# A change to a kernel

A Trainium2 kernel in raw Bass. Each change is traced through the code before it is run; then its result is given, and at the end why.

## The inputs

From the reference program:

~~~python
kernel_name = 'mk_prb_d4_jaxref_r8_6cdce6'
~~~

The reference program's inputs, by name, type and shape:

~~~text
L0_attn_x: float32 [2, 512, 256]
L0_attn_q_kernel: float32 [256, 256]
L0_attn_k_kernel: float32 [256, 64]
L0_attn_v_kernel: float32 [256, 64]
L0_attn_out_kernel: float32 [256, 256]
L0_ffn_router_w: float32 [256, 8]
L0_ffn_w1: float32 [8, 256, 512]
L0_ffn_v1: float32 [8, 256, 512]
L0_ffn_w2: float32 [8, 512, 256]
L1_attn_wq: float32 [256, 256]
L1_attn_bq: float32 [256]
L1_attn_wk: float32 [256, 256]
L1_attn_bk: float32 [256]
L1_attn_wv: float32 [256, 256]
L1_attn_bv: float32 [256]
L1_attn_wo: float32 [256, 256]
L1_attn_bo: float32 [256]
L1_ffn_SU_ug: float32 [256]
L1_ffn_SU_dp: float32 [1024]
L1_ffn_Wscale_ug: float32 [2048]
L1_ffn_Wscale_dp: float32 [256]
L1_ffn_W_up: float32 [1024, 256]
L1_ffn_W_gate: float32 [1024, 256]
L1_ffn_W_down: float32 [256, 1024]
L2_attn_Wq: float32 [256, 256]
L2_attn_bq: float32 [256]
L2_attn_Wk: float32 [256, 256]
L2_attn_bk: float32 [256]
L2_attn_Wv: float32 [256, 256]
L2_attn_bv: float32 [256]
L2_attn_Wo: float32 [256, 256]
L2_attn_bo: float32 [256]
L2_ffn_Wg: float32 [8, 256]
L2_ffn_W1: float32 [8, 128, 256]
L2_ffn_W2: float32 [8, 256, 128]
L2_ffn_W3: float32 [8, 128, 256]
L2_ffn_bias: float32 [8]
L3_attn_W_qkvz: float32 [256, 12288]
L3_attn_W_ba: float32 [256, 64]
L3_attn_conv_kernel: float32 [4, 1, 8192]
L3_attn_A_log: float32 [32]
L3_attn_dt_bias: float32 [32]
L3_attn_norm_weight: float32 [128]
L3_attn_W_out: float32 [4096, 256]
L3_ffn_lut: float32 [16]
L3_ffn_gate_idx: int32 [688, 256]
L3_ffn_up_idx: int32 [688, 256]
L3_ffn_down_idx: int32 [256, 688]
~~~

## The kernel

This version passes the check below. Parts that the changes do not touch are left out, as marked.

~~~python
from contextlib import ExitStack
import numpy as np
import concourse.bass as bass
from concourse import mybir
F32 = mybir.dt.float32
I32 = mybir.dt.int32
U32 = mybir.dt.uint32
ALU = mybir.AluOpType
ACT = mybir.ActivationFunctionType
AX = mybir.AxisListType
P = 128
B, T, C = 2, 512, 256
# ... lines 13 to 15 left out
NH, HD = 16, 16
HP = 32
HG = P // HP
NG = NH // HG
BANK = 512
class Stage:
    stale = []
    def __init__(self, nc, name):
        self.nc, self.name, self.ctx, self.sem_ctx, self.sems = nc, name, ExitStack(), ExitStack(), []
# ... lines 25 to 37 left out
    def buf(self, name, shape, dtype=F32):
        return self.ctx.enter_context(self.nc.sbuf_tensor(f"{self.name}_{name}", shape, dtype))
    def sem(self, name):
        self.sems.append(self.sem_ctx.enter_context(self.nc.semaphore(f"{self.name}_{name}")))
        return self.sems[-1]
def layer_norm(nc, name, ps, x, xn, mean_of, ident, ahead=None):
    with Stage(nc, name) as s:
# ... lines 45 to 52 left out
        with nc.Block() as block:
# ... lines 54 to 100 left out
            def _(act):
# ... lines 102 to 108 left out
                for b in range(B):
                    of = slice(b * ST, (b + 1) * ST)
                    act.wait_ge(var_ready, b + 1)
                    act.activation(rstd[:, of], ps[:, B + b, of], ACT.Sqrt,
                                   bias=eps[:, 0:1]).then_inc(std_ready, 1)
# ... lines 114 to 118 left out
    def __init__(self, s, d, weights, first, entries, buf=None):
        self.weights, self.first, self.d = weights, first, d
        buf = buf or s.buf
# ... lines 122 to 151 left out
        self.bias = s.buf("expert_bias", [P, E_ALL])
# ... lines 153 to 336 left out
def rope_and_experts(nc, whole, ps, d, x, xn, ident, looked_up):
    with Stage(nc, "a0") as s:
# ... lines 339 to 341 left out
        XS = 4
# ... lines 343 to 412 left out
        with nc.Block() as block:
# ... lines 414 to 457 left out
            def _(pe):
# ... lines 459 to 541 left out
                def gate(i, e):
                    pe.wait_ge(xt_ready, i + 1)
                    if i < E_ALL:
                        pe.wait_ge(w_loaded[i], 3 * 16)
                    if i >= 2:
                        pe.wait_ge(silu_ready, i - 1)
                    up(i, e, 0, H1, h_psum)
# ... lines 549 to 646 left out
            def _(act):
                def take_std(r):
# ... lines 649 to 651 left out
                    act.activation(rstd[:, r, :], ps[:, RMS_BANK[r], 0:ST], ACT.Sqrt, bias=eps[:, 0:1],
                                   scale=1.0 / C).then_inc(std_ready, 1)
                for t in range(NT):
                    kind, b, g = tile(t)
                    act.wait_ge(proj_ready, t + 1)
                    act.activation(qk[:, b * NG + g, kind, :], ps[:, t % 3, :], ACT.Copy).then_inc(raw_ready, 1)
# ... lines 658 to 667 left out
                for n in range(HG * GROUPS):
# ... lines 669 to 671 left out
                    act.activation(probs[:, n % PROBS, :], ps[:, score_bank[n], :], ACT.Exp,
                                   scale=HD ** -0.5).then_inc(probs_ready, 1)
                def take_x(i):
# ... lines 675 to 677 left out
                    act.activation(xt[:, i % 2, :, :].rearrange("p k t -> p (k t)"),
                                   ps[:, XT, 0:C], ACT.Copy).then_inc(xt_ready, 1)
# ... lines 680 to 684 left out
                def take_gated(i):
# ... lines 686 to 688 left out
                    act.activation(gt[:, i % 2, :, :].rearrange("p f t -> p (f t)"), ps[:, GT, :],
                                   ACT.Copy).then_inc(gt_ready, 1)
                def take_y(i):
# ... lines 692 to 694 left out
                    act.activation(y[:, i % 2, :], ps[:, Y + i % 2, 0:C], ACT.Copy,
                                   scale=xs[:, i % XS, C:C + 1]).then_inc(y_ready, 1)
# ... lines 697 to 707 left out
            def _(pool):
# ... lines 709 to 717 left out
                def turn_by_cos(t):
# ... lines 719 to 722 left out
                    pool.tensor_tensor(by_cos[:, t % 2, :], qk[:, b * NG + g, kind, :],
                                       turned[:, 0, t // NG, :], ALU.mult).then_inc(cos_done, 1)
# ... lines 725 to 745 left out
            def _(dve):
# ... lines 747 to 763 left out
                def turn_tables(r):
# ... lines 765 to 767 left out
                    for c in range(2):
                        dve.tensor_tensor(turned[:, c, r, :], rope[:, c, :], ps[:, RMS_BANK[r], :],
                                          ALU.mult).then_inc(turned_ready, 1)
                def turn_by_sin(t):
# ... lines 772 to 776 left out
                    dve.tensor_tensor(by_sin[:, t % 2, :], ps[:, SWAP_BANK + t % 2, :],
                                      turned[:, 1, t // NG, :], ALU.mult).then_inc(sin_done, 1)
# ... lines 779 to 794 left out
                def weigh_heads(i):
# ... lines 796 to 798 left out
                    dve.tensor_tensor(heads[:, i, :], mixed[:, i % 2, :], recip[:, i % 2, :],
                                      ALU.mult).then_inc(heads_ready, 1)
# ... lines 801 to 804 left out
                def gate(i):
                    dve.wait_ge(up_psum, i + 1)
                    dve.wait_ge(silu_ready, i + 1)
                    if i >= 2:
                        dve.wait_ge(gt_psum, i - 1)
                    dve.tensor_tensor(gated[:, i % 2, :], act_h[:, i % 2, :], ps[:, H3 + i % 2, :],
                                      ALU.mult).then_inc(gated_ready, 1)
# ... lines 812 to 832 left out
def alibi_attention(nc, ps, d, x, xn, norm, then):
    with Stage(nc, "a1") as s:
# ... lines 835 to 885 left out
        with nc.Block() as block:
# ... lines 887 to 1022 left out
            def _(act):
                def take_q(i):
                    act.wait_ge(q_psum, i + 1)
                    act.activation(q_all[:, i, :], ps[:, Q_BANK, :], ACT.Identity,
                                   bias=side[:, i % NG:i % NG + 1]).then_inc(q_ready, 1)
                def take_k(i):
                    act.wait_ge(k_psum, i + 1)
                    act.activation(k_all[:, i, :], ps[:, K_BANK, :], ACT.Identity,
                                   bias=bk[:, i % NG:i % NG + 1]).then_inc(k_taken, 1)
                def take_top(i):
# ... lines 1033 to 1035 left out
                    act.activation(top_rows[:, i % 2, :], ps[:, Q_BANK, :], ACT.Copy).then_inc(top_taken, 1)
                def take_v(t):
# ... lines 1038 to 1040 left out
                    act.activation(values[:, 2 * t:2 * t + 2, :, 0:HD],
                                   ps[:, K_BANK, :].rearrange("p (t h e) -> p t h e", t=2, h=NH),
                                   ACT.Copy).then_inc(v_taken, 1)
# ... lines 1044 to 1055 left out
                def copy_mixed(i):
# ... lines 1057 to 1059 left out
                    act.activation(mixed[:, i % 2, :], ps[:, Q_BANK + i % 2, :], ACT.Copy).then_inc(mixed_ready, 1)
                for n in range(ALL_UNITS):
# ... lines 1062 to 1065 left out
                    act.activation(probs[:, n % RING, :, 0:(ST - kt) * P], ps[:, banks(ALL_UNITS + n), 0:(ST - kt) * P],
                                   ACT.Exp, scale=HD ** -0.5).then_inc(probs_ready, 1)
# ... lines 1068 to 1071 left out
            def _(pool):
# ... lines 1073 to 1098 left out
                for i in range(NI):
                    pool.wait_ge(mixed_ready, i + 1)
                    pool.wait_ge(recip_ready, ST * (i + 1))
                    pool.tensor_tensor(heads[:, i, :], mixed[:, i % 2, :], recip[:, i % 2, :],
                                       ALU.mult).then_inc(heads_ready, 1)
# ... lines 1104 to 1148 left out
def linear_and_experts(nc, whole, ps, d, x, xn, ident, norm):
    with Stage(nc, "a2") as s:
        w = s.buf("w", [P, 3, KC, C])
        wo, bias, bo = s.buf("wo", [P, KC, C]), s.buf("bias", [P, 3, KC]), s.buf("bo", [P, KC])
# ... lines 1153 to 1156 left out
        def load(sp):
            route.load_first(sp)
            sp.dma_start(w[:, :, :, :], d["a2_w"].rearrange("q (k p) n -> p q k n", p=P)).then_inc(loaded, 16)
            sp.dma_start(bias[:, :, :], d["a2_bias"]).then_inc(loaded, 16)
# ... lines 1161 to 1194 left out
        with nc.Block() as block:
# ... lines 1196 to 1312 left out
            def _(act):
# ... lines 1314 to 1318 left out
                for t in range(NT):
# ... lines 1320 to 1322 left out
                    if kind == 2:
                        act.activation(val[:, m * B + b, :], at, ACT.Identity,
                                       bias=bias[:, kind, m:m + 1]).then_inc(val_ready, 1)
                        continue
                    act.activation(expo[:, n, :], at, ACT.Exp, bias=bias[:, kind, m:m + 1]).then_inc(exp_ready, 1)
                    act.activation(relu[:, n, :], at, ACT.Relu, bias=bias[:, kind, m:m + 1]).then_inc(relu_ready, 1)
                    n += 1
                def take_x(i):
# ... lines 1331 to 1333 left out
                    act.activation(xt[:, i % DEEP, :, :].rearrange("p k t -> p (k t)"), ps[:, XT[i % 2], 0:C],
                                   ACT.Copy).then_inc(xt_ready, 1)
# ... lines 1336 to 1340 left out
                def take_y(i):
# ... lines 1342 to 1344 left out
                    act.activation(y[:, i % YS, :], ps[:, Y[i % 2], 0:C], ACT.Copy,
                                   scale=xs[:, i, C:C + 1]).then_inc(y_ready, 1)
# ... lines 1347 to 1365 left out
            def _(dve):
# ... lines 1367 to 1378 left out
                for n in range(KC * B):
                    dve.wait_ge(phi_ready, n + 1)
                    dve.wait_ge(val_ready, n + 1)
                    dve.tensor_tensor(val[:, n, :], expo[:, n, :], val[:, n, :], ALU.mult).then_inc(kv_ready, 1)
                for n in range(KC * B):
                    dve.wait_ge(kv_ready, n + 1)
                    dve.tensor_tensor_scan(total[:, n, :], ones[:, :], val[:, n, :], 0.0,
                                           ALU.mult, ALU.add).then_inc(total_ready, 1)
                for n in range(KC * B):
                    phi(KC * B + n)
                for b in range(B):
                    for m in range(KC):
# ... lines 1391 to 1393 left out
                        dve.scalar_tensor_tensor(total[:, n, :], expo[:, KC * B + n, :], HD ** -0.5,
                                                 total[:, n, :], ALU.mult, ALU.mult).then_inc(ctx_ready, 1)
# ... lines 1396 to 1401 left out
                def gate(i):
                    dve.wait_ge(silu_ready, i + 1)
                    if i >= DEEP:
                        dve.wait_ge(gt_psum, i - DEEP + 1)
                    dve.tensor_tensor(gated[:, i % DEEP, :], act_h[:, i % 2, :], ps[:, H[i % 2], FF:2 * FF],
                                      ALU.mult).then_inc(gated_ready, 1)
# ... lines 1408 to 1434 left out
        self.gate, self.up = s.buf("w_gate", [P, KC, self.INTER]), s.buf("w_up", [P, KC, self.INTER])
# ... lines 1436 to 1460 left out
def hadamard_layer(nc, s, ps, d, x, xn, looked_up, weights):
# ... lines 1462 to 1478 left out
    with nc.Block() as block:
# ... lines 1480 to 1520 left out
        def _(act):
            for q in range(4):
                act.wait_ge(w_psum, q + 1)
                act.activation(w_down[:, 2 * q:2 * q + 2, :].rearrange("p f n -> p (f n)"), ps[:, 4 + q, :],
                               ACT.Copy, scale=1.0 / 32).then_inc(w_ready, 1)
            for n in range(KC * B):
                act.wait_ge(xh_psum, n + 1)
                act.activation(xh[:, n // B, n % B * T:(n % B + 1) * T], ps[:, n, :], ACT.Copy,
                               scale=1.0 / 16).then_inc(xh_ready, 1)
            act.wait_ge(small, 6 * 16)
            for t in range(TILES):
                act.wait_ge(up_ready, t + 1)
                act.activation(act_h[:, t % 2, :], ps[:, t % 2, :], ACT.Silu,
                               scale=sc_gate[:, t // B:t // B + 1]).then_inc(silu_ready, 1)
        @block.vector
        def _(dve):
            dve.wait_ge(small, 6 * 16)
            dve.tensor_tensor(sc_both[:, :], sc_up[:, :], su_dp[:, :], ALU.mult).then_inc(both_ready, 1)
            for k in range(KC):
                dve.tensor_scalar(signed[:, k, :], xn[:, k, :], su_ug[:, k:k + 1], None,
                                  ALU.mult).then_inc(signed_ready, 1)
# ... lines 1542 to 1546 left out
            for t in range(TILES):
# ... lines 1548 to 1551 left out
                dve.scalar_tensor_tensor(gated[:, t % 4, :], ps[:, 2 + t % 2, :], sc_both[:, f:f + 1],
                                         act_h[:, t % 2, :], ALU.mult, ALU.mult).then_inc(gated_ready, 1)
                for n in (2 * t, 2 * t + 1):
                    look.unit(dve, n, n, LUT // 2 + n // 4)
            for b in range(B):
                dve.wait_ge(down_done, TILES - B + b + 1)
                for m in range(KC):
                    part = x[:, m, b * T:(b + 1) * T]
                    dve.scalar_tensor_tensor(part, ps[:, 4 + b * KC + m, :], sc_dp[:, m:m + 1], part,
                                             ALU.mult, ALU.add).then_inc(added, 1)
KH, VPK = 16, 2
VH = KH * VPK
TAPS = 4
CH = T // P
PR = B * VPK
def delta_and_looked_up(nc, ps, d, x, xn, norm, looked_up):
    K_G, K_NBETA, K_BETA, K_NEG, K_LEFT, K_END, K_GC = range(7)
# ... lines 1569 to 1571 left out
    F_TILES = WF * B
    W = CH * KH
    SB = 16
# ... lines 1575 to 1580 stand in the diff
    g_dram = nc.dram_tensor("a3_g_dram", (TT * VH, P), F32).ap()
    with Stage(nc, "a3") as s:
        w_ba, dt_bias, a_log = s.buf("w_ba", [P, KC, 2 * VH]), s.buf("dt_bias", [P, VH]), s.buf("a_log", [P, VH])
# ... lines 1584 to 1592 left out
        w_qkv, w_z = s.buf("w_qkv", [P, KC, 4 * P]), s.buf("w_z", [P, KC, VPK * P])
        w_out = s.buf("w_out", [P, VPK, C])
# ... lines 1595 to 1620 left out
        zs = s.buf("zs", [P, 2, TT, VPK * P])
        low, decay, grown = (s.buf(n, [P, PR, P]) for n in ("low", "decay", "grown"))
        gc_turned, gc_rows = s.buf("gc_turned", [P, 2, P]), s.buf("gc_rows", [P, 2, PR, P])
        v0, v0_off = s.buf("v0", [P, 3, PR, P]), s.buf("v0_off", [P, 3, PR, HP])
# ... lines 1625 to 1631 stand in the diff
        xf, sq, xnorm, out_t = (s.buf(n, [P, PR, P]) for n in ("xf", "sq", "xnorm", "out_t"))
        sums, var, rstd = s.buf("sums", [P, PR]), s.buf("var", [P, PR]), s.buf("rstd", [P, PR])
        act_h = [of[:, :, :].rearrange("p r t -> p (r t)") for of in (sq, out_t)]
# ... lines 1635 to 1638 left out
        def sems(*names):
            return [s.sem(n) for n in names]
        (filled,) = sems("filled")
        (filled_raw, cleared) = sems("filled_raw", "cleared")
        (ba_ready, g_act, g_step, sums_ready, gates_ready) = sems(
            "ba_ready", "g_act", "g_step", "sums_ready", "gates_ready")
        (proj_ready, raw_ready, conv_step, conv_ready, qkv_ready, z_ready, zs_ready) = sems(
            "proj_ready", "raw_ready", "conv_step", "conv_ready", "qkv_ready", "z_ready", "zs_ready")
        (kq_ready, vrow_psum, krow_psum, low_ready, decay_ready, grown_ready) = sems(
            "kq_ready", "vrow_psum", "krow_psum", "low_ready", "decay_ready", "grown_ready")
        (gc_psum, gc_turned_ready, gc_stored) = sems("gc_psum", "gc_turned_ready", "gc_stored")
        gc_loaded = sems("gc_loaded0", "gc_loaded1")
        (at_ready, v0_ready, qg_ready, vrow_ready, krow_ready) = sems(
            "at_ready", "v0_ready", "qg_ready", "vrow_ready", "krow_ready")
        (v0_stored, off_loaded, l_loaded, sub_step, sub_done, t_stored, t_loaded, widened) = sems(
            "v0_stored", "off_loaded", "l_loaded", "sub_step", "sub_done", "t_stored", "t_loaded", "widened")
        (wa_psum, wa_ready, a_psum, za_ready, tb_ready, wb_psum, wb_ready, b_psum) = sems(
            "wa_psum", "wa_ready", "a_psum", "za_ready", "tb_ready", "wb_psum", "wb_ready", "b_psum")
        (zh_ready, th_ready, wc_psum, wc_ready, c_psum, inv_ready) = sems(
            "zh_ready", "th_ready", "wc_psum", "wc_ready", "c_psum", "inv_ready")
        (ks_psum, rest_ready, x_psum, vnew_ready, o_psum, ds_psum, state_ready) = sems(
            "ks_psum", "rest_ready", "x_psum", "vnew_ready", "o_psum", "ds_psum", "state_ready")
# ... lines 1661 to 1666 stand in the diff
        SMALL = 13
        BG, BK, BT, BO, BW, BZ, BH, BR = range(8)
        PROJ = (BW, BZ, BH)
# ... lines 1670 to 1676 left out
        def bank(n):
            return ps[:, n, :].rearrange("p (r t) -> p r t", r=PR)
        def narrow(n):
            return ps[:, n, 0:PR * HP].rearrange("p (r t) -> p r t", r=PR)
        def upper(n):
            return ps[:, n, PR * P // 2:].rearrange("p (r t) -> p r t", r=PR)
        def lower(n):
            return ps[:, n, 0:PR * P // 2].rearrange("p (r t) -> p r t", r=PR)
        def gate(kind, w, r):
            tt, vh = r // VPK * CH + w % CH, w // CH * VPK + r % VPK
            return gates[:, kind * TT + tt, vh:vh + 1]
# ... lines 1688 to 1706 left out
        with nc.Block() as block:
            @block.sync
            def _(sp):
                def load_gates(w):
# ... lines 1711 to 1714 left out
                    rows = g_dram.rearrange("(b c n) t -> c b n t", b=B, c=CH)[c, :, VPK * h:VPK * (h + 1), :]
                    sp.dma_start(gc_rows[:, w % 2, :, :].rearrange("p (b v) t -> p b v t", b=B),
                                 rows.partition_broadcast(P)).then_inc(gc_loaded[w % 2], 16)
                def spread(w):
                    sp.wait_ge(v0_ready, PR * (w + 1))
                    sp.dma_start(v_dram[w % 2, 0:P * PR * P].rearrange("(p r c) -> p r c", p=P, r=PR),
                                 v0[:, w % 3, :, :]).then_inc(v0_stored, 16)
                    if w >= 1:
                        sp.wait_ge(off_loaded, 64 * w)
                    for k in range(4):
                        of = slice(k * HP, k * HP + SB)
                        sp.dma_start(v0_off[of, w % 3, :, SB:],
                                     v0[of, w % 3, :, k * HP + SB:(k + 1) * HP]).then_inc(off_loaded, 16)
# ... lines 1728 to 1782 left out
            def _(pe):
# ... lines 1784 to 1801 left out
                def part(w, n):
# ... lines 1803 to 1805 left out
                    if n % 2 == 0:
                        at = bg_parts.index(parts[n])
                        if at:
# ... lines 1809 to 1814 stand in the diff
                    g, t = parts[n]
                    if t < 8:
                        project(g, t, (BG, BK)[n % 2])
                    else:
                        project_z(g, t - 8, (BG, BK)[n % 2])
                def make_scores(w):
                    before = parts_of(w - 3)
                    if before:
# ... lines 1823 to 1828 stand in the diff
                    for b in range(B):
                        mm = pe.matmul(bank(BK)[:, 2 * b:2 * b + 2, :], chunk(w, 1, b),
                                       qkv[:, w // CH % 2, 0:2, b, w % CH * P:(w % CH + 1) * P],
                                       start=True, stop=True)
                    mm.then_inc(kq_ready, 1)
                def turn_values(w):
# ... lines 1835 to 1838 left out
                    for r in range(PR):
                        mm = pe.transpose(bank(BT)[:, r, :], chunk(w, 2 + r % VPK, r // VPK), ident[:, :])
# ... lines 1841 to 1846 left out
                def join_a(w):
# ... lines 1848 to 1851 left out
                    for r in range(PR):
                        for q in Q4:
                            mm = pe.matmul(narrow(BW)[q, r, :], v0_off[q, w % 3, r, :], t_wide[q, 1, r, :],
                                           start=True, stop=True)
                    mm.then_inc(wa_psum, 1)
                def close_a(w):
                    pe.wait_ge(wa_ready, w + 1)
# ... lines 1859 to 1864 stand in the diff
                    for r in range(PR):
                        for k in range(3):
                            q, at_col = Q4[k], Q4[k % 2]
                            mm = pe.matmul(lower(BH)[q, r, at_col], t_wide[q, 0, r, :], wa[q, r, :],
                                           start=True, stop=True)
                    mm.then_inc(a_psum, 1)
                def join_b(w):
                    pe.wait_ge(tb_ready, w + 1)
                    for r in range(PR):
                        for k in (0, 2):
                            mm = pe.matmul(narrow(BW)[Q4[k + 1], r, :], v0[Q4[k], w % 3, r, Q4[k + 1]],
                                           tb[Q4[k], r, :], start=True, stop=True)
                    mm.then_inc(wb_psum, 1)
                def close_b(w):
                    pe.wait_ge(wb_ready, w + 1)
                    pe.wait_ge(za_ready, w + 1)
                    for r in range(PR):
                        for k in (0, 2):
                            pe.matmul(bank(BZ)[Q4[k], r, Q4[k + 1]], wb[Q4[k + 1], r, :], za[Q4[k + 1], r, :],
                                      start=True, stop=True)
                        mm = pe.matmul(lower(BH)[Q4[1], r, Q4[0]], za[Q4[1], r, :], wb[Q4[1], r, :],
                                       start=True, stop=True)
# ... lines 1887 to 1901 stand in the diff
                    if w >= 2:
                        pe.wait_ge(ot_ready, w - 1)
# ... lines 1904 to 1906 left out
                    for b in range(B):
                        mm = pe.matmul(bank(BR)[:, VPK * b:VPK * (b + 1), :], chunk(w, 1, b),
                                       state[:, VPK * b:VPK * (b + 1), :], start=True, stop=True)
                    mm.then_inc(ks_psum, 1)
                def solve(w):
                    if w % CH == 0:
# ... lines 1913 to 1918 stand in the diff
                        mm = pe.matmul(bank(BR)[:, r, :], inv[:, w % 2, r, :], right, start=True, stop=True)
                    mm.then_inc(x_psum, 1)
# ... lines 1921 to 1953 left out
                def project_out(w):
# ... lines 1955 to 1961 left out
                    for m in range(KC):
                        for v in range(VPK):
                            mm = pe.matmul(bank(BO)[:, B * m:B * (m + 1), :], w_out[:, v, m * P:(m + 1) * P],
                                           out_t[:, v::VPK, :], start=v == 0, stop=v == VPK - 1)
# ... lines 1966 to 2096 left out
            def _(act):
                def copy_raw(g, t, of):
# ... lines 2099 to 2102 left out
                    act.activation(raw[:, mt, b, TAPS - 1:], ps[:, of, :], ACT.Copy).then_inc(raw_ready, 1)
# ... lines 2104 to 2111 left out
                def part(w, n):
                    parts = parts_of(w)
                    if n < len(parts):
                        g, t = parts[n]
                        if t < 8:
# ... lines 2117 to 2122 stand in the diff
                def grow(w):
                    act.wait_ge(gc_loaded[w % 2], 16 * (w // 2 + 1))
                    if w >= 1:
                        act.wait_ge(qg_ready, w)
                    act.activation(grown[:, :, :], gc_rows[:, w % 2, :, :], ACT.Exp).then_inc(grown_ready, 1)
                def make_values(w):
                    act.wait_ge(vrow_psum, w + 1)
                    act.activation(v_row[:, w % 4, :, :], bank(BT), ACT.Copy).then_inc(vrow_ready, 1)
                def make_keys(w):
                    act.wait_ge(krow_psum, w + 1)
                    for r in range(PR):
                        act.activation(k_row[:, w % 4, r, :], bank(BT)[:, r // VPK, :], ACT.Copy,
                                       scale=gate(K_LEFT, w, r)).then_inc(krow_ready, 1)
                def copy_tb(w):
                    act.wait_ge(a_psum, w + 1)
                    act.activation(tb[0:3 * HP, :, :], lower(BH)[0:3 * HP, :, 0:HP], ACT.Copy).then_inc(tb_ready, 1)
                def copy_wb(w):
                    act.wait_ge(wb_psum, w + 1)
# ... lines 2141 to 2153 stand in the diff
                        act.activation(v_new[:, r, :], bank(BR)[:, r, :], ACT.Copy,
                                       scale=gate(K_BETA, w, r)).then_inc(vnew_ready, 1)
                def square(w):
# ... lines 2157 to 2162 left out
                def copy_out(w):
# ... lines 2164 to 2166 left out
                    act.activation(out_t[:, :, :], bank(BR), ACT.Copy, scale=nw[:, 0:1]).then_inc(ot_ready, 1)
# ... lines 2168 to 2173 left out
                act.activation(a_log[:, :], a_log[:, :], ACT.Exp).then_inc(g_act, 1)
# ... lines 2175 to 2177 left out
                act.activation(z_b[:, :, :], z_b[:, :, :], ACT.Exp, scale=-1.0).then_inc(g_act, 1)
                act.wait_ge(g_act, 3)
                act.activation(z_b[:, :, :], z_b[:, :, :], ACT.Ln, bias=1.0).then_inc(g_act, 1)
# ... lines 2181 to 2183 left out
                for kind, n in ((K_LEFT, 5), (K_NEG, 6), (K_END, 7)):
                    act.activation(gates[:, kind * TT:(kind + 1) * TT, :],
                                   gates[:, kind * TT:(kind + 1) * TT, :], ACT.Exp).then_inc(g_act, 1)
# ... lines 2187 to 2189 left out
                silu(0, 0)
                for t in range(5, 8):
                    copy_raw(0, t, PROJ[t % 3])
# ... lines 2193 to 2198 stand in the diff
                silu(0, 2)
                f_silu(2)
                silu(0, 3)
                make_values(0)
                for n in range(3):
# ... lines 2204 to 2209 stand in the diff
                make_values(1)
                for n in range(3):
                    part(-1, n)
# ... lines 2213 to 2215 left out
                    silu_z(0, n, PROJ[n % 3])
                for t in range(WF, F_TILES):
                    f_silu(t)
# ... lines 2219 to 2224 stand in the diff
                        new_values(w - 1)
                    part(w, 0)
                    if made(w):
# ... lines 2228 to 2239 left out
                    if made(w - 1):
                        square(w - 1)
                    if silus:
# ... lines 2243 to 2255 stand in the diff
            @block.gpsimd
            def _(pool):
# ... lines 2258 to 2265 left out
                def normed(w):
# ... lines 2267 to 2269 left out
                    pool.tensor_tensor(xnorm[:, :, :], xf[:, :, :],
                                       rstd[:, :].unsqueeze(2).broadcast_to([P, PR, P]), ALU.mult
                                       ).then_inc(xnorm_ready, 1)
                def substitute(w):
# ... lines 2274 to 2282 left out
                    for j in range(1, SB - 1):
                        n = SB - 1 - j
                        pool.wait_ge(sub_step, steps * w + 2 * j)
                        pool.tensor_tensor(term[:, 0:j, j + 1:], z[:, 0:j, j:j + 1].broadcast_to([HP, j, n]),
                                           rows[:, j:j + 1, j + 1:].broadcast_to([HP, j, n]),
                                           ALU.mult).then_inc(sub_step, 1)
# ... lines 2289 to 2301 left out
            def _(dve):
                def convolve(g, i, j):
# ... lines 2304 to 2306 left out
                    if j == 0:
# ... lines 2308 to 2310 left out
                        dve.tensor_scalar(to, rows, tap, None, ALU.mult).then_inc(conv_step, 1)
                        return
                    dve.wait_ge(conv_step, 12 * g + 3 * i + j)
                    dve.scalar_tensor_tensor(to, rows, tap, to, ALU.mult,
# ... lines 2315 to 2320 left out
                def make_low(w):
                    dve.wait_ge(gc_loaded[w % 2], 16 * (w // 2 + 1))
                    if w >= 1:
                        dve.wait_ge(decay_ready, w)
                    for r in range(PR):
                        dve.scalar_tensor_tensor(low[:, r, :], gc_rows[:, w % 2, r, :], gate(K_GC, w, r), floor[:, :],
                                                 ALU.subtract, ALU.min).then_inc(low_ready, 1)
                def make_at(w):
                    dve.wait_ge(kq_ready, w + 1)
                    dve.wait_ge(decay_ready, w + 1)
                    dve.tensor_tensor(
                        at[:, w % 4, :, :].rearrange("p (b v) t -> p b v t", b=B),
                        bank(BK)[:, 0::2, :].unsqueeze(2).broadcast_to([P, B, VPK, P]),
                        decay[:, :, :].rearrange("p (b v) t -> p b v t", b=B), ALU.mult).then_inc(at_ready, 1)
                def make_v0(w):
                    dve.wait_ge(kq_ready, w + 1)
                    dve.wait_ge(decay_ready, w + 1)
# ... lines 2338 to 2343 stand in the diff
                        qg[:, w % 4, :, :].rearrange("p (b v) t -> p b v t", b=B),
                        qkv[:, w // CH % 2, 0, :, w % CH * P:(w % CH + 1) * P].unsqueeze(2).broadcast_to(
                            [P, B, VPK, P]),
                        grown[:, :, :].rearrange("p (b v) t -> p b v t", b=B), ALU.mult).then_inc(qg_ready, 1)
                def widen(w):
                    dve.wait_ge(t_loaded, 16 * (w + 1))
                    dve.tensor_tensor(t_wide[:, :, :, :].rearrange("p k r (h c) -> p (k r) h c", h=2),
                                      t_narrow[:, :, :, :].rearrange("p k r c -> p (k r) c").unsqueeze(2).broadcast_to(
                                          [P, 2 * PR, 2, SB]),
                                      side[:, :, :].unsqueeze(1).broadcast_to([P, 2 * PR, 2, SB]),
                                      ALU.mult).then_inc(widened, 1)
                def close_wa(w):
                    dve.wait_ge(wa_psum, w + 1)
                    dve.tensor_tensor(wa[:, :, :], narrow(BW), ident32[:, :].unsqueeze(1).broadcast_to([P, PR, HP]),
                                      ALU.add).then_inc(wa_ready, 1)
                def copy_za(w):
                    dve.wait_ge(a_psum, w + 1)
                    for k in (1, 3):
                        cp = dve.tensor_copy(za[Q4[k], :, :], bank(BZ)[Q4[k], :, Q4[k]])
# ... lines 2363 to 2369 stand in the diff
                    dve.wait_ge(ks_psum, grown_before(w))
                    dve.wait_ge(vrow_ready, w + 1)
                    for r in range(PR):
                        dve.scalar_tensor_tensor(rest[:, r, :], bank(BR)[:, r, :], gate(K_NEG, w, r),
                                                 v_row[:, w % 4, r, :], ALU.mult, ALU.add).then_inc(rest_ready, 1)
                def gated(w):
# ... lines 2376 to 2381 left out
                    dve.scalar_tensor_tensor(xf[:, :, :].rearrange("p (b v) t -> p b (v t)", b=B),
                                             bank(BO).rearrange("p (b v) t -> p b (v t)", b=B), float(P) ** -0.5,
                                             zs[:, w // CH % 2, w % CH::CH, :], ALU.mult, ALU.mult).then_inc(xf_ready, 1)
                def carry(w):
# ... lines 2386 to 2391 left out
                    for r in range(PR):
                        dve.scalar_tensor_tensor(state[:, r, :], state[:, r, :], gate(K_END, w, r),
                                                 bank(BR)[:, r, :], ALU.mult, ALU.add).then_inc(state_ready, 1)
                def reduce(w):
# ... lines 2396 to 2398 left out
                    dve.tensor_scalar(var[:, :], sums[:, :], 1.0 / P, 1e-6, ALU.mult, ALU.add).then_inc(var_ready, 1)
# ... lines 2400 to 2405 left out
                def f_mul(t):
# ... lines 2407 to 2411 left out
                    dve.tensor_tensor(f_gated[t % 4][0:rows, :], act_h[t % 2][0:rows, :],
                                      ps[0:rows, f_bank(t, 1), :], ALU.mult).then_inc(gated_ready, 1)
# ... lines 2414 to 2417 left out
                        dve.tensor_tensor(to, to, ps[:, F_OUT[m], :], ALU.add).then_inc(f_added, 1)
                def kind(k):
# ... lines 2420 to 2426 stand in the diff
                dve.tensor_tensor(z_a[:, :, :], ba[:, :, VH:], dt_bias[:, :].unsqueeze(1).broadcast_to([P, TT, VH]),
                                  ALU.add).then_inc(g_step, 1)
                dve.wait_ge(g_act, 1)
                dve.tensor_scalar(a_log[:, :], a_log[:, :], -1.0, None, ALU.mult).then_inc(g_step, 1)
# ... lines 2431 to 2434 left out
                dve.tensor_tensor(kind(K_G), z_b[:, :, :], a_log[:, :].unsqueeze(1).broadcast_to([P, TT, VH]),
                                  ALU.mult).then_inc(g_step, 1)
# ... lines 2437 to 2441 left out
                dve.tensor_copy(kind(K_GC), gc).then_inc(g_step, 1)
# ... lines 2443 to 2445 left out
                dve.tensor_tensor(kind(K_LEFT), total, kind(K_GC), ALU.subtract).then_inc(g_step, 1)
# ... lines 2447 to 2454 left out
                dve.tensor_scalar(kind(K_NBETA), kind(K_BETA), -1.0, None, ALU.mult).then_inc(g_step, 1)
                dve.wait_ge(g_step, 7)
                dve.tensor_scalar(kind(K_NEG), kind(K_NEG), -1.0, None, ALU.mult).then_inc(gates_ready, 1)
                dve.wait_ge(gates_ready, 1)
                f_mul(0)
                make_low(0)
# ... lines 2461 to 2466 stand in the diff
                    convolve(0, 3, j)
                f_mul(2)
                make_qg(0)
                make_low(1)
                conv(-2, 0)
                f_mul(3)
# ... lines 2473 to 2478 stand in the diff
                conv(-1, 0)
                f_mul(5)
# ... lines 2481 to 2486 left out
                for n in (BZ, BH):
                    dve.memset(ps[:, n, :], 0.0).then_inc(cleared, 1)
                f_add(1)
                for w in range(W + 2):
# ... lines 2491 to 2495 left out
                    if made(w + 2):
                        make_v0(w + 2)
# ... lines 2498 to 2503 stand in the diff
                    if made(w + 2):
                        make_qg(w + 2)
# ... lines 2506 to 2537 left out
def _constants():
# ... lines 2539 to 2541 left out
    inv = (f(1.0) / (f(10000.0) ** frac)).astype(f)
    ang = np.arange(T, dtype=f)[:, None] * inv[None, :]
# ... lines 2544 to 2638 left out
        ps = s.ctx.enter_context(nc.psum_tensor("ps", [P, 8, BANK], F32))
# ... lines 2640 to 2673 left out
~~~

## The check

Each version is built for the chip and then run in the instruction-level simulator with its race detector on. The run must end, and the outputs must be finite and agree with the reference within bounds. A version can fail by a data race, a semaphore race, a deadlock, NaN or inf, wrong values, a read of memory that it has not written, or a refusal by the build. The simulator fills memory that was never written with NaN and refuses most reads of bytes that still belong to an earlier tile.

## Change 1, to the kernel above

~~~diff
--- before.py
+++ after.py
@@ -1575,6 +1575,7 @@
     NB = P // SB
     Q4 = [slice(k * HP, (k + 1) * HP) for k in range(4)]
     FIRST, SECOND = slice(0, P // 2), slice(P // 2, P)
+    NEAR, FAR = VPK, PR - VPK
     PITCH = SB * PR * P + SB
     v_dram = nc.dram_tensor("a3_v_dram", (2, NB * PITCH), F32).ap()
     t_dram = nc.dram_tensor("a3_t_dram", (2, P, 2, PR, SB), F32).ap()
@@ -1625,7 +1626,9 @@
         l16, z16, term = s.buf("l16", [HP, 2, SB * SB]), s.buf("z16", [HP, 2, 2, SB * SB]), s.buf("term", [HP, SB, SB])
         t_narrow, t_wide = s.buf("t_narrow", [P, 2, PR, SB]), s.buf("t_wide", [P, 2, PR, HP])
         wa, wb, za, tb = (s.buf(n, [P, PR, HP]) for n in ("wa", "wb", "za", "tb"))
-        wc, z_half, t_half = (s.buf(n, [P, PR, P // 2]) for n in ("wc", "z_half", "t_half"))
+        t_half = s.buf("t_half", [P, PR, P // 2])
+        wc = s.buf("wc", [P, NEAR, P // 2])
+        decay_far, v_far = s.buf("decay_far", [P, FAR, P // 2]), s.buf("v_far", [P, 3, FAR, P // 2])
         inv = s.buf("inv", [P, 2, PR, P])
         at, qg, v_row, k_row = (s.buf(n, [P, 4, PR, P]) for n in ("at", "qg", "v_row", "k_row"))
         state, rest, v_new = (s.buf(n, [P, PR, P]) for n in ("state", "rest", "v_new"))
@@ -1661,6 +1664,7 @@
         (xf_ready, sq_ready, var_ready, rstd_ready, xnorm_ready, ot_psum, ot_ready, y_psum, added) = sems(
             "xf_ready", "sq_ready", "var_ready", "rstd_ready", "xnorm_ready", "ot_psum",
             "ot_ready", "y_psum", "added")
+        (decay_far_ready, far_ready, t_far_ready) = sems("decay_far_ready", "far_ready", "t_far_ready")
         (stored,) = sems("stored")
         (up_ready, silu_ready, gated_ready, down_done, f_added) = sems(
             "f_up_ready", "f_silu_ready", "f_gated_ready", "f_down_done", "f_added")
@@ -1809,6 +1813,7 @@
                             wait_part(pe, bg_parts[at - 1])
                     elif n == 1:
                         pe.wait_ge(v0_ready, PR * (w + 3))
+                        pe.wait_ge(far_ready, w + 3)
                         pe.wait_ge(at_ready, w + 3)
                     else:
                         wait_part(pe, parts[n - 2])
@@ -1823,6 +1828,7 @@
                         wait_part(pe, before[len(before) // 2 * 2 - 1])
                     elif w >= 1:
                         pe.wait_ge(v0_ready, PR * w)
+                        pe.wait_ge(far_ready, w)
                         pe.wait_ge(at_ready, w)
                     if w % CH == 0:
                         pe.wait_ge(qkv_ready, 4 * (w // CH) + 4 if w else 2)
@@ -1859,6 +1865,7 @@
                     if w >= 1:
                         pe.wait_ge(inv_ready, w)
                         pe.wait_ge(th_ready, w)
+                        pe.wait_ge(t_far_ready, FAR * w)
                     for r in range(PR):
                         for q in Q4:
                             pe.matmul(bank(BZ)[q, r, q], wa[q, r, :], t_wide[q, 0, r, :], start=True, stop=True)
@@ -1887,15 +1894,21 @@
                     mm.then_inc(b_psum, 1)
                 def join_c(w):
                     pe.wait_ge(th_ready, w + 1)
-                    for r in range(PR):
-                        mm = pe.matmul(upper(BW)[SECOND, r, :], v0[FIRST, w % 3, r, SECOND], t_half[FIRST, r, :],
-                                       start=True, stop=True)
+                    pe.wait_ge(zh_ready, w + 1)
+                    pe.wait_ge(far_ready, w + 1)
+                    for r in range(NEAR):
+                        pe.matmul(upper(BW)[SECOND, r, :], v0[FIRST, w % 3, r, SECOND], t_half[FIRST, r, :],
+                                  start=True, stop=True)
+                        mm = pe.matmul(upper(BW)[FIRST, r, :], v_far[SECOND, w % 3, r, :],
+                                       inv[SECOND, w % 2, NEAR + r, SECOND], start=True, stop=True)
                     mm.then_inc(wc_psum, 1)
                 def close_c(w):
                     pe.wait_ge(wc_ready, w + 1)
-                    pe.wait_ge(zh_ready, w + 1)
-                    for r in range(PR):
-                        mm = pe.matmul(bank(BZ)[FIRST, r, SECOND], wc[SECOND, r, :], z_half[SECOND, r, :],
+                    pe.wait_ge(t_far_ready, FAR * (w + 1))
+                    for r in range(NEAR):
+                        pe.matmul(bank(BZ)[FIRST, r, SECOND], wc[SECOND, r, :],
+                                  inv[SECOND, w % 2, r, SECOND], start=True, stop=True)
+                        mm = pe.matmul(upper(BH)[FIRST, r, :], t_half[FIRST, NEAR + r, :], wc[FIRST, r, :],
                                        start=True, stop=True)
                     mm.then_inc(c_psum, 1)
                 def recall(w):
@@ -1913,6 +1926,7 @@
                         pe.wait_ge(vrow_ready, w + 1)
                     else:
                         pe.wait_ge(rest_ready, PR * grown_before(w))
+                    pe.wait_ge(zh_ready, w + 1)
                     pe.wait_ge(inv_ready, w + 1)
                     for r in range(PR):
                         right = v_row[:, w % 4, r, :] if w % CH == 0 else rest[:, r, :]
@@ -2117,6 +2131,13 @@
                             copy_raw(g, t, (BG, BK)[n % 2])
                         else:
                             silu_z(g, t - 8, (BG, BK)[n % 2])
+                def make_decay_far(w):
+                    act.wait_ge(gc_loaded[w % 2], 16 * (w // 2 + 1))
+                    if w >= 1:
+                        act.wait_ge(far_ready, w)
+                    for r in range(FAR):
+                        act.activation(decay_far[SECOND, r, :], gc_rows[SECOND, w % 2, NEAR + r, FIRST], ACT.Exp,
+                                       bias=gate(K_GC, w, NEAR + r)[SECOND, :], scale=-1.0).then_inc(decay_far_ready, 1)
                 def make_decay(w):
                     act.wait_ge(low_ready, PR * (w + 1))
                     act.activation(decay[:, :, :], low[:, :, :], ACT.Exp).then_inc(decay_ready, 1)
@@ -2141,13 +2162,22 @@
                     act.activation(wb[:, :, :], narrow(BW), ACT.Copy).then_inc(wb_ready, 1)
                 def copy_half(w):
                     act.wait_ge(b_psum, w + 1)
-                    act.activation(t_half[FIRST, :, :], lower(BH)[FIRST, :, :], ACT.Copy).then_inc(th_ready, 1)
+                    act.activation(t_half[FIRST, 0:NEAR, :], lower(BH)[FIRST, 0:NEAR, :],
+                                   ACT.Copy).then_inc(th_ready, 1)
+                def copy_top(w):
+                    act.activation(inv[FIRST, w % 2, :, FIRST], bank(BZ)[FIRST, :, FIRST], ACT.Copy)
+                def copy_far(w):
+                    for r in range(NEAR, PR):
+                        act.activation(t_half[FIRST, r, :], lower(BH)[FIRST, r, :], ACT.Copy,
+                                       scale=gate(K_NBETA, w, r)[FIRST, :]).then_inc(t_far_ready, 1)
                 def copy_wc(w):
                     act.wait_ge(wc_psum, w + 1)
-                    act.activation(wc[SECOND, :, :], upper(BW)[SECOND, :, :], ACT.Copy).then_inc(wc_ready, 1)
-                def copy_whole(w):
+                    act.activation(wc[:, :, :], upper(BW)[:, 0:NEAR, :], ACT.Copy).then_inc(wc_ready, 1)
+                def copy_corners(w):
                     act.wait_ge(c_psum, w + 1)
-                    act.activation(inv[:, w % 2, :, :], bank(BZ), ACT.Copy).then_inc(inv_ready, 1)
+                    act.activation(inv[FIRST, w % 2, 0:NEAR, SECOND], bank(BZ)[FIRST, 0:NEAR, SECOND], ACT.Copy)
+                    act.activation(inv[FIRST, w % 2, NEAR:, SECOND], upper(BH)[FIRST, 0:FAR, :],
+                                   ACT.Copy).then_inc(inv_ready, 1)
                 def new_values(w):
                     act.wait_ge(x_psum, w + 1)
                     for r in range(PR):
@@ -2193,6 +2223,7 @@
                 silu(0, 1)
                 f_silu(0)
                 act.wait_ge(gates_ready, 1)
+                make_decay_far(0)
                 make_decay(0)
                 grow(0)
                 f_silu(1)
@@ -2204,6 +2235,7 @@
                     part(-2, n)
                 make_keys(0)
                 f_silu(3)
+                make_decay_far(1)
                 make_decay(1)
                 grow(1)
                 f_silu(4)
@@ -2219,6 +2251,7 @@
                 for w in range(W + 2):
                     silus = parts_of(w) if w % CH == 1 else []
                     if made(w + 2):
+                        make_decay_far(w + 2)
                         make_decay(w + 2)
                         grow(w + 2)
                     if made(w - 1):
@@ -2243,13 +2276,15 @@
                         silu(w // CH + 1, 1)
                     if made(w):
                         copy_wc(w)
+                        copy_far(w)
+                        copy_top(w)
                     if silus:
                         silu(w // CH + 1, 2)
                     part(w, 2)
                     if silus:
                         silu(w // CH + 1, 3)
                     if made(w):
-                        copy_whole(w)
+                        copy_corners(w)
                     part(w, 3)
                     if made(w + 2):
                         make_keys(w + 2)
@@ -2338,6 +2373,12 @@
                     for r in range(PR):
                         dve.scalar_tensor_tensor(v0[:, w % 3, r, :], bank(BK)[:, 2 * (r // VPK) + 1, :], gate(K_NBETA, w, r),
                                                  decay[:, r, :], ALU.mult, ALU.mult).then_inc(v0_ready, 1)
+                def make_far(w):
+                    dve.wait_ge(kq_ready, w + 1)
+                    dve.wait_ge(decay_far_ready, FAR * (w + 1))
+                    dve.tensor_tensor(v_far[SECOND, w % 3, :, :],
+                                      bank(BK)[SECOND, 3, FIRST].unsqueeze(1).broadcast_to([P // 2, FAR, P // 2]),
+                                      decay_far[SECOND, :, :], ALU.mult).then_inc(far_ready, 1)
                 def make_qg(w):
                     dve.wait_ge(grown_ready, w + 1)
                     dve.tensor_tensor(
@@ -2363,7 +2404,7 @@
                     cp.then_inc(za_ready, 1)
                 def copy_z_half(w):
                     dve.wait_ge(b_psum, w + 1)
-                    dve.tensor_copy(z_half[SECOND, :, :], bank(BZ)[SECOND, :, SECOND]).then_inc(zh_ready, 1)
+                    dve.tensor_copy(inv[SECOND, w % 2, :, SECOND], bank(BZ)[SECOND, :, SECOND]).then_inc(zh_ready, 1)
                 def make_right(w):
                     if w % CH == 0:
                         return
@@ -2420,7 +2461,8 @@
                     return gates[:, k * TT:(k + 1) * TT, :]
                 dve.memset(raw[:, :, :, 0:TAPS - 1], 0.0).then_inc(filled_raw, 1)
                 dve.memset(v0_off[:, :, :, :], 0.0).then_inc(filled_raw, 1)
-                dve.wait_ge(filled_raw, 2)
+                dve.memset(inv[:, :, :, :], 0.0).then_inc(filled_raw, 1)
+                dve.wait_ge(filled_raw, 3)
                 dve.wait_ge(small, SMALL * 16)
                 dve.wait_ge(ba_ready, 1)
                 ba = ps[:, 0, :].rearrange("p (t n) -> p t n", t=TT)
@@ -2461,6 +2503,7 @@
                 for j in range(TAPS):
                     convolve(0, 2, j)
                 make_v0(0)
+                make_far(0)
                 f_mul(1)
                 make_at(0)
                 for j in range(TAPS):
@@ -2473,6 +2516,7 @@
                 for j in range(1, TAPS):
                     conv(-2, j)
                 make_v0(1)
+                make_far(1)
                 f_mul(4)
                 make_at(1)
                 make_qg(1)
@@ -2498,6 +2542,7 @@
                     if made(w):
                         widen(w)
                     if made(w + 2):
+                        make_far(w + 2)
                         make_at(w + 2)
                     if made(w):
                         close_wa(w)
~~~

### Trace

1. The hunks, in order.
- NEAR = VPK = 2 and FAR = PR - VPK = 2.
- Buffers: `z_half` is dropped, `wc` shrinks to [128, 2, 64], and `decay_far` [128, 2, 64] and `v_far` [128, 3, 2, 64] are new.
- Semaphores: `decay_far_ready`, `far_ready`, `t_far_ready`.
- PE `part` and `make_scores` gain `far_ready` waits for bank BK. `close_a` gains a `t_far_ready` wait.
- `join_c` and `close_c`: rows r = 0, 1 take the old route. Rows 2, 3 go through `v_far`, the upper half of BW on partitions 0-63, and the upper half of BH. `solve` gains a `zh_ready` wait.
- ACT: `make_decay_far`, a narrowed `copy_half`, `copy_far`, and `copy_top`, `copy_corners` in place of `copy_whole`; `copy_wc` covers all partitions. Calls are added.
- DVE: `make_far`; `copy_z_half` now writes `inv`; `inv` is memset and `filled_raw` goes to 3; calls are added.

2. Size. Before, three [P, 4, 64] fp32 buffers took 3072 bytes per partition. After: `t_half` 1024, `wc` 512, `decay_far` 512, `v_far` 1536, in all 3584. Growth is 512 bytes; the full total cannot be formed from the printed lines. Three more semaphores are taken, and the stage's full count is not printed either.

3. Is the far algebra right? `v0[i,t]` is kk[i,t] * nbeta(i) * exp(gc[t] - gc[i]) above the diagonal. `make_decay_far` puts exp(-gc[i] + gc[j]) at partition j in SECOND, column i in FIRST. `make_far` multiplies by `bank(BK)[SECOND, 3, FIRST]`. For r = 2, 3 the old index 2 * (r // VPK) + 1 is 3 as well, and kk is symmetric, being `chunk(w, 1, b)` against itself. The missing nbeta(i) enters in `copy_far` with `scale=gate(K_NBETA, w, r)[FIRST, :]`. Near gives T^T B Z from `wc[SECOND]` and Z. Far gives wc[FIRST] = B'Z and then (nbeta T)^T B'Z, the same product. The values close.

4. Are the shapes and partitions legal? `bank(BK)[SECOND, 3, FIRST]` is [64, 64], broadcast to [64, 2, 64], and `decay_far[SECOND]` is [64, 2, 64]. The one PSUM input is within the limit the Trainium skill's PSUM page gives VectorE. The matmuls contract 64 partitions with both operands starting at 0 or both at 64, and outputs start at 0 or 64. In `join_c` the row-0 tile writes partitions 64-127 and the row-64 tile writes 0-63, so the quadrants of BW are disjoint. In `close_c` the two row tiles write different banks, BZ and BH. These close.

5. Who writes every byte of `inv` before `solve`? [SECOND, FIRST] comes from `dve.memset(inv...)`. [SECOND, SECOND] comes from `copy_z_half`, [FIRST, FIRST] from `copy_top`, and [FIRST, SECOND] from the two activations of `copy_corners`: rows 0, 1 from BZ and rows 2, 3 from `upper(BH)[FIRST, 0:FAR, :]`. DVE waits `filled_raw` 3 before its later `gates_ready` increment, which ACT awaits, so the memset precedes the ACT writes. `solve` waits `zh_ready` w+1 and `inv_ready` w+1. ScalarE is a strict FIFO, and `inv_ready` sits on its last copy. Coverage closes.

6. Can a slot of `v_far` be overwritten early? `make_far(w+2)` uses slot (w+2)%3 = (w-1)%3, last read by `join_c(w-1)`. It waits `kq_ready` w+3, raised by `make_scores(w+2)`. That comes after `join_c(w-1)` if PE's loop order, in left-out lines, matches the order used for `v0`, which has the same slots and the same reader. `inv` slot w%2 is rewritten after `b_psum` w+1, and the place of `solve(w-2)` before it is likewise in left-out lines. Neither shows a fault.

7. Deadlock? w = 0: ACT `make_decay_far(0)` needs only `gc_loaded[0]` >= 16. `make_far(0)` needs `kq_ready` 1 and `decay_far_ready` 2. w = 1: ACT waits `far_ready` 1, and DVE issues `make_far(0)` right after `make_v0(0)`. Middle, w = 5: `make_decay_far(7)` waits `far_ready` 7, which `make_far(6)` raises in DVE's trip 4. PE's `part(w, 1)` waits `far_ready` w+3 just as it waits `at_ready` w+3, and `make_far` stands before `make_at`. The last builds are guarded by `made(w + 2)` on both sides. In the solve chain, `join_c` waits `zh_ready`, which `copy_z_half` raises after its wait for `b_psum`, and `close_c` waits `t_far_ready` 2(w+1), raised by `copy_far` before ACT waits `c_psum`. No cycle is visible.

8. Bank BH: `copy_far` reads `lower(BH)[FIRST, r, :]` while `close_c` later writes `upper(BH)[FIRST]`, same bank and quadrants. `pe.wait_ge(t_far_ready, FAR * (w + 1))` waits for both copies, so this pair is ordered.

9. Bank BZ: is the new `copy_top` ordered against `close_c`? ACT issues
`copy_wc(w)`, `copy_far(w)`, `copy_top(w)`.
`copy_top` reads `bank(BZ)[FIRST, :, FIRST]` and has no increment. PE's `close_c` waits `wc_ready` w+1 and `t_far_ready` 2(w+1), then writes `bank(BZ)[FIRST, r, SECOND]`. At w = 0, `wc_ready` = 1 comes from `copy_wc` and `t_far_ready` = 2 from the second activation of `copy_far`. Both are raised before `copy_top` has run. The reader's first signal is `inv_ready` in `copy_corners`, which itself waits for `c_psum`, after `close_c`. So nothing orders `copy_top` before the BZ writes.

10. Does the overlap matter? Bytes differ: columns 0-63 of each r are read, 64-127 written. Partitions 0-63 are quadrants 0 and 1 for both, and BZ is one 2 KiB bank. The Trainium skill's PSUM page says a TensorE write and a ScalarE read in one bank and quadrant at the same time collide even at disjoint columns, and asks for semaphores by bank and quadrant. Before the change, every ACT read of BZ, in `copy_whole`, came after `c_psum`, so there was no such pair. `copy_top` streams 4 * 64 = 256 elements, some 213 ns at 0.833 ns each plus a fixed part. At w = 0 it starts just as PE is released, so the overlap is expected there.

11. Neighbouring pairs. `close_a(w+1)` waits `inv_ready` w+1, which covers `copy_top(w)` by FIFO order. DVE's read of `bank(BZ)[SECOND]` ends before `join_c`, hence before `close_c`. `copy_half` reads BH while `copy_z_half` reads BZ. Only the pair in step 9 is open.

12. Weighing. Values, coverage and progress close on the printed lines. The one fault found is ACT's unsignalled read of BZ beside PE's write into the same bank and quadrants, open from chunk 0. It is a PSUM bank conflict and not a byte overlap, so a detector that compared bytes alone would let it by; that is the main doubt. The forecast is a race report on bank BZ between `copy_top` and `close_c`.

Verdict before the run: it fails with a data race (chance of passing: 27 in 100).

### Result

The version failed with a data race.

~~~text
PsumBankConflict: PSUM bank conflict (core 0): PE WRITE(ps) and the earlier Activation READ(ps) both use PSUM bank 5, partitions 0-31, and nothing orders them: the earlier instruction is Activation instruction #577 and engine PE is only synchronized with Activation instructions through #576.
Prior Instruction I-20265 : ACT Activation out=[dt.float32@a3_inv_set:[[1024, 64], [128, 4], [1, 64]]] in=[dt.float32@ps_set+2560:[[4096, 64], [128, 4], [1, 64]], 0, 1, 0] func=ActivationFunctionType.Copy 
Current Instruction I-10674 :  PE Matmult wait:S[a3_t_far_ready]>=2 out=[dt.float32@ps_set+2624:[[4096, 64], [1, 64]]] in=[dt.float32@a3_inv_set+65600:[[1024, 64], [1, 64]], dt.float32@a3_wc_set+8192:[[128, 64], [1, 64]]] start_tensor_calc=True stop_tensor_calc=True tile_size=(64, 64) tile_position=(64, 0) 
~~~

## Trying a fix

Step 9 found it: the `copy_top` read is Activation #577, while PE's `close_c` write to `ps` bank 5 waits `a3_t_far_ready` >= 2 and knows Activation only through #576, the last `copy_far`. Issuing `copy_top` first puts its read behind that existing wait.

~~~diff
--- before.py
+++ after.py
@@ -2277,6 +2277,6 @@
                     if made(w):
                         copy_wc(w)
+                        copy_top(w)
                         copy_far(w)
-                        copy_top(w)
                     if silus:
                         silu(w // CH + 1, 2)
~~~

With `copy_top` ahead of `copy_far`, the second increment of `t_far_ready` in each chunk comes from a later ScalarE instruction, so `close_c` is ordered after the BZ read. No count, buffer or semaphore changes, and `copy_top` still follows the `b_psum` wait of `copy_half`. The remaining risk is a fault hidden behind the first stop, such as reuse of `inv` or `v_far` across chunks through left-out PE lines. That risk is modest. Chance of passing: 86 in 100.

The patched version passed the check.

The run confirms that the wait for the last increment of `copy_far` is enough for this check once `copy_top` stands ahead of it; the patched version was not run on a chip. The call of `copy_half` stands in left-out lines, but the printed waits give the order after `b_psum` all the same: `copy_wc` waits `wc_psum`, and `join_c` waits `th_ready` before it raises that. The patch cures the fault, with no wait or semaphore added. It gives up only the overlap of `copy_top` with the matmuls of `close_c`, which was the fault itself, and keeps the whole change. The printed lines show no second place to mend.

## Why change 1 failed

The rule that decides the case goes by bank and quadrant, not by bytes: the message and the Trainium skill's PSUM page both state it. `t_far_ready` counts the copies of `copy_far`, which read `lower(BH)` and write the rows of `t_half` that `close_c` takes. It covers BZ as well only when the BZ read stands ahead of its last increment in ScalarE's FIFO. Before the change `copy_whole` read BZ only after `c_psum`, behind the matmuls of `close_c`.

On a chip, the PSUM page gives `PSUM_COLLISION` for such an overlap, with mostly wrong data for the reader.

The trace in hindsight. The forecast was right, and step 9 decided it. Step 10 is false in "every ACT read of BZ, in `copy_whole`, came after `c_psum`": ACT also reads that bank through `copy_raw(0, t, PROJ[t % 3])`, where t = 7 gives index 1, BZ. Only the read of the inverse in `copy_whole` came after `c_psum`. Step 9 passes over `part(w, 2)` when it calls `inv_ready` the first signal after `copy_top`: where that part has a tile for `copy_raw`, `raw_ready` is raised on the same queue before it. This does not order `close_c`, whose waits are for `wc_ready` and `t_far_ready`. The result settles the doubt of step 12: the detector reports a bank conflict although the bytes differ. Step 6 rested on left-out lines for PE's loop order and for the place of `solve(w-2)`; step 2 left the space total and the semaphore count open. The run of the patched version met no fault there.

To carry over. When one PSUM copy is split into several on the same engine, check each bank and quadrant it reads: where the next writer there on another engine relies on an increment of this engine, take that increment from the last of those reads, from a later compute instruction on that FIFO queue or from a drain after them, even where the columns are disjoint.
